# Router logits moved to another PSUM bank, and the tile attention product and its evacuation moved earlier in the slot

A Trainium2 kernel in raw Bass, reviewed for correctness before it was run.

## The reference

~~~python
import numpy as np
import jax
import jax.numpy as jnp
def _softmax(x, axis=-1):
    return jax.nn.softmax(x, axis=axis)
def _gelu(x):
    return jax.nn.gelu(x, approximate=True)
def _silu(x):
    return jax.nn.silu(x)
def _sigmoid(x):
    return jax.nn.sigmoid(x)
def _layernorm(x, axis=-1, eps=1e-05):
    m = jnp.mean(x, axis=axis, keepdims=True)
    v = jnp.var(x, axis=axis, keepdims=True)
    return (x - m) / jnp.sqrt(v + eps)
def _scatter_add(tgt, idx, src, axis=0):
    return tgt.at[idx].add(src)
def _segment_sum(src, seg, n):
    return jax.ops.segment_sum(src, seg, n)
kernel_name = 'mk_adaln_d1_jaxref_r4_191584'
def setup_inputs(seed: int=0):
    np.random.seed(seed)
    _w = jnp.asarray
    def _L0_attn_setup():
        import jax, jax.numpy as jnp
        import numpy as np
        D_MODEL = 256
        N_HEADS = 16
        D_HEAD = D_MODEL // N_HEADS
        EPS = 1e-06
        def _phi(x):
            return jax.nn.elu(x) + 1.0
        key = jax.random.key(seed)
        k1, k2, k3 = jax.random.split(key, 3)
        x = jax.random.normal(k1, (4, 1024, D_MODEL), dtype=jnp.float32)
        s = 1.0 / np.sqrt(D_MODEL)
        w_qkv = jax.random.uniform(k2, (3 * D_MODEL, D_MODEL), minval=-s, maxval=s, dtype=jnp.float32)
        w_out = jax.random.uniform(k3, (D_MODEL, D_MODEL), minval=-s, maxval=s, dtype=jnp.float32)
        return {'x': x, 'w_qkv': w_qkv, 'w_out': w_out}
    _L0_attn_in = _L0_attn_setup()
    def _L0_ffn_setup():
        import math
        import jax, jax.numpy as jnp
        import numpy as np
        D_MODEL = 256
        D_HIDDEN = 512
        N_EXPERTS = 8
        TOP_K = 2
        CAPACITY_FACTOR = 1.25
        def _moe_forward(x, w_router, w_gate, w_down):
            B, T, D = x.shape
            N = B * T
            xf = x.reshape(N, D)
            logits = xf.astype(jnp.float32) @ w_router.T
            gates = jax.nn.softmax(logits, axis=-1)
            topk_gates, topk_idx = jax.lax.top_k(gates, TOP_K)
            expert_mask = jax.nn.one_hot(topk_idx, N_EXPERTS, dtype=jnp.int32).sum(axis=1)
            capacity = math.ceil(N / N_EXPERTS * CAPACITY_FACTOR)
            position_in_expert = jnp.cumsum(expert_mask, axis=0) - 1
            expert_mask = expert_mask * (position_in_expert < capacity)
            keep = jnp.take_along_axis(expert_mask, topk_idx, axis=1) > 0
            topk_gates = topk_gates * keep
            topk_gates = topk_gates / (topk_gates.sum(axis=-1, keepdims=True) + 1e-06)
            hidden = jax.nn.silu(xf @ w_gate.T)
            combine = (topk_gates[:, :, None] * jax.nn.one_hot(topk_idx, N_EXPERTS, dtype=topk_gates.dtype)).sum(axis=1)
            y = jnp.zeros((N, D), dtype=x.dtype)
            for e in range(N_EXPERTS):
                y = y + combine[:, e:e + 1] * (hidden @ w_down[e].T)
            return y.reshape(B, T, D)
        key = jax.random.key(seed)
        k0, k1, k2, k3 = jax.random.split(key, 4)
        B, T = (2, 512)
        x = jax.random.normal(k0, (B, T, D_MODEL), dtype=jnp.float32)
        w_router = jax.random.normal(k1, (N_EXPERTS, D_MODEL), dtype=jnp.float32) * 0.02
        w_gate = jax.random.normal(k2, (D_HIDDEN, D_MODEL), dtype=jnp.float32) * 0.02
        w_down = jax.random.normal(k3, (N_EXPERTS, D_MODEL, D_HIDDEN), dtype=jnp.float32) * 0.02
        return {'x': x, 'w_router': w_router, 'w_gate': w_gate, 'w_down': w_down}
    _L0_ffn_in = _L0_ffn_setup()
    _L0_c = _w((lambda *s: np.random.randn(*s).astype(np.float32) * 0.05)(4, 256))
    _L0_wmod = _w((lambda *s: np.random.randn(*s).astype(np.float32) * 0.05)(256, 6 * 256) * 256 ** (-0.5))
    _d = {'L0_attn_x': _L0_attn_in['x'], 'L0_attn_w_qkv': _L0_attn_in['w_qkv'], 'L0_attn_w_out': _L0_attn_in['w_out'], 'L0_ffn_w_router': _L0_ffn_in['w_router'], 'L0_ffn_w_gate': _L0_ffn_in['w_gate'], 'L0_ffn_w_down': _L0_ffn_in['w_down'], 'L0_c': _L0_c, 'L0_wmod': _L0_wmod}
    _x0 = _d['L0_attn_x']
    _d['L0_attn_x'] = jax.random.normal(jax.random.fold_in(jax.random.key(seed), 1), (4, 2048, 256), dtype=_x0.dtype)
    del _x0
    return _d
def reference(L0_attn_x, L0_attn_w_qkv, L0_attn_w_out, L0_ffn_w_router, L0_ffn_w_gate, L0_ffn_w_down, L0_c, L0_wmod):
    def _L0_attn_ref(x, w_qkv, w_out):
        import jax, jax.numpy as jnp
        import numpy as np
        D_MODEL = 256
        N_HEADS = 16
        D_HEAD = D_MODEL // N_HEADS
        EPS = 1e-06
        def _phi(x):
            return jax.nn.elu(x) + 1.0
        B, L, D = x.shape
        H, dh = (N_HEADS, D_HEAD)
        qkv = jnp.einsum('bld,ed->ble', x, w_qkv)
        qkv = qkv.reshape(B, L, 3, H, dh).transpose(2, 0, 3, 1, 4)
        q, k, v = (_phi(qkv[0]), _phi(qkv[1]), qkv[2])
        qT = q.transpose(2, 0, 1, 3)
        kT = k.transpose(2, 0, 1, 3)
        vT = v.transpose(2, 0, 1, 3)
        S0 = jnp.zeros((B, H, dh, dh), dtype=x.dtype)
        z0 = jnp.zeros((B, H, dh), dtype=x.dtype)
        def step(carry, inp):
            S, z = carry
            q_t, k_t, v_t = inp
            S = S + k_t[..., :, None] * v_t[..., None, :]
            z = z + k_t
            num = jnp.einsum('bhde,bhd->bhe', S, q_t)
            den = jnp.maximum(jnp.sum(z * q_t, axis=-1, keepdims=True), EPS)
            return ((S, z), num / den)
        _, out = jax.lax.scan(step, (S0, z0), (qT, kT, vT))
        out = out.transpose(1, 0, 2, 3).reshape(B, L, D)
        return jnp.einsum('bld,ed->ble', out, w_out)
    def _L0_ffn_ref(x, w_router, w_gate, w_down):
        import math
        import jax, jax.numpy as jnp
        import numpy as np
        D_MODEL = 256
        D_HIDDEN = 512
        N_EXPERTS = 8
        TOP_K = 2
        CAPACITY_FACTOR = 1.25
        def _moe_forward(x, w_router, w_gate, w_down):
            B, T, D = x.shape
            N = B * T
            xf = x.reshape(N, D)
            logits = xf.astype(jnp.float32) @ w_router.T
            gates = jax.nn.softmax(logits, axis=-1)
            topk_gates, topk_idx = jax.lax.top_k(gates, TOP_K)
            expert_mask = jax.nn.one_hot(topk_idx, N_EXPERTS, dtype=jnp.int32).sum(axis=1)
            capacity = math.ceil(N / N_EXPERTS * CAPACITY_FACTOR)
            position_in_expert = jnp.cumsum(expert_mask, axis=0) - 1
            expert_mask = expert_mask * (position_in_expert < capacity)
            keep = jnp.take_along_axis(expert_mask, topk_idx, axis=1) > 0
            topk_gates = topk_gates * keep
            topk_gates = topk_gates / (topk_gates.sum(axis=-1, keepdims=True) + 1e-06)
            hidden = jax.nn.silu(xf @ w_gate.T)
            combine = (topk_gates[:, :, None] * jax.nn.one_hot(topk_idx, N_EXPERTS, dtype=topk_gates.dtype)).sum(axis=1)
            y = jnp.zeros((N, D), dtype=x.dtype)
            for e in range(N_EXPERTS):
                y = y + combine[:, e:e + 1] * (hidden @ w_down[e].T)
            return y.reshape(B, T, D)
        return _moe_forward(x, w_router, w_gate, w_down)
    x = L0_attn_x
    mod = (_silu(L0_c) @ L0_wmod).reshape(L0_c.shape[0], 6, 1, -1)
    sa, ca, ga, sb, cb, gb = (mod[:, 0], mod[:, 1], mod[:, 2], mod[:, 3], mod[:, 4], mod[:, 5])
    ga = (2 * (ga >= 0) - 1) * jnp.maximum(jnp.abs(ga), 0.25)
    gb = (2 * (gb >= 0) - 1) * jnp.maximum(jnp.abs(gb), 0.25)
    h = _layernorm(x, axis=-1) * (1 + ca) + sa
    x = x + ga * _L0_attn_ref(h, L0_attn_w_qkv, L0_attn_w_out)
    h = _layernorm(x, axis=-1) * (1 + cb) + sb
    x = x + gb * _L0_ffn_ref(h, L0_ffn_w_router, L0_ffn_w_gate, L0_ffn_w_down)
    return x
_drawn_inputs = setup_inputs
def setup_inputs(seed=0):
    import zlib
    import numpy as np
    out = dict(_drawn_inputs(seed))
    spreads = {}
    factors = {'L0_attn_w_qkv': 8.0,
     'L0_attn_w_out': 8.0,
     'L0_ffn_w_router': 5.86,
     'L0_ffn_w_gate': 5.214,
     'L0_ffn_w_down': 5.135,
     'L0_c': 4.64,
     'L0_wmod': 4.574}
    for name, (base, spread) in spreads.items():
        noise = np.random.default_rng([zlib.crc32(name.encode()), seed]).standard_normal(out[name].shape)
        drawn = base * np.exp(spread * noise) if base else spread * noise
        out[name] = jnp.asarray(drawn.astype(out[name].dtype))
    for name, factor in factors.items():
        out[name] = (out[name] * factor).astype(out[name].dtype)
    return out
~~~

## The kernel before

This version passed the check below.

Parts that the change does not touch are left out, as marked.

~~~python
from contextlib import ExitStack
import concourse.bass as bass
from concourse import mybir
F32 = mybir.dt.float32
BF16 = mybir.dt.bfloat16
F32R = mybir.dt.float32r
I32 = mybir.dt.int32
ALU = mybir.AluOpType
ACT = mybir.ActivationFunctionType
AX_X = mybir.AxisListType.X
P = 128
D = 256
DC = D // P
H = 16
DH = D // H
HC = H // DC
VW = 32
CH = P // 2
SW = DH + 1
SPLIT = ((0, 0), (0, 1), (1, 0))
BATCH = 4
SEQ = 2048
TOK = BATCH * SEQ
TILES = TOK // P
GT = 4
GROUPS = TILES // GT
GW = GT * P
TPB = SEQ // P
GPB = TPB // GT
E = 8
F = 512
FC = F // P
CAP = 1280
SLOTS = E * CAP
ROW = D + 4 + D
BW = 256
BS = CAP // BW
EARLY = 8
RUN = (0, 1, 2)
PLACED = 6
BIG = 1.0e5
LN_EPS = 1e-5
DEN_EPS = 1e-6
NR = 28
def adaln_block(nc, x, wqkv, wo, wr, wg, wd, c, wmod, out, xe, mod_rows):
    with ExitStack() as ctx:
        def sb(name, shape, dt=F32):
            return ctx.enter_context(nc.sbuf_tensor(name, shape, dt))
        def ps(name):
            return ctx.enter_context(nc.psum_tensor(name, [P, 512], F32))
        def sem(name):
            return ctx.enter_context(nc.semaphore(name))
        X = sb("X", [P, TILES, D])
        QT = sb("QT", [P, 2, DC, GW])
        QM = sb("QM", [P, 2, 2, DC, P])
        KT = sb("KT", [P, 2, DC, GW])
        VA = sb("VA", [P, 2, GT, H, SW])
# ... lines 58 to 62 left out
        EX = sb("EX", [P, 2, GW])
# ... lines 64 to 67 left out
        AK = sb("AK", [P, 2 * D])
# ... lines 69 to 79 left out
        MB = sb("MB", [P, BATCH, 4, D])
# ... lines 81 to 129 left out
        with ExitStack() as attention:
            Sm = attention.enter_context(nc.sbuf_tensor("Sm", [P, 2, H, P], F32))
        QS = sb("QS", [P, 2, FC, BW], F32R)
        KS = sb("KS", [P, 2, DC, BW], F32R)
        VS = sb("VS", [P, 2, DC, BW], F32R)
# ... lines 135 to 156 left out
        WD = [[wq_flat[:, k * 1024:(k + 1) * 1024].rearrange("p (f n) -> p f n", f=FC) for k in range(2)],
# ... lines 158 to 160 left out
        XT = [a.rearrange("p (k c n) -> p k c n", k=2, c=DC)
# ... lines 162 to 166 left out
        PM = ctx.enter_context(nc.psum_tensor("PM", [P, 2, 512], F32))
        PJ, MD = [PJ0[:], PM[:, 0, :]], PM[:, 1, :]
        SCW = ctx.enter_context(nc.psum_tensor("SCW", [P, 4, 512], F32))
        SC = [SCW[:, k, :] for k in range(2)]
        KR, MA = SCW[:, 2, :], SCW[:, 3, :]
        OB = SCW[:, :, 2 * P:2 * P + DC * CH].rearrange("p (b k) (c i) -> p k b c i", k=2, c=DC)
        SB = ps("SB")
        lg_ps = PJ[1][:, P:2 * P].rearrange("p (t w) -> p t w", t=GT)
        pos_sb = SB[:, 2 * P:2 * P + GT * E].rearrange("p (t e) -> p t e", t=GT)
        pos_pj = PJ[1][:, 0:GT * E].rearrange("p (t e) -> p t e", t=GT)
        last_lg = KR[:, 0:GT * 32].rearrange("p (t w) -> p t w", t=GT)
        last_pos = KR[:, 256:256 + GT * E].rearrange("p (t e) -> p t e", t=GT)
        def pos_of(g):
            return last_pos if g == GROUPS - 1 else pos_pj if g == GROUPS - 2 else pos_sb
        x_in = [sem("x_in0"), sem("x_in1")]
        w_in = sem("w_in")
# ... lines 183 to 218 left out
        state_full = sem("state_full")
        state_read = sem("state_read")
        sbd_half = sem("sbd_half")
        sbd_done = sem("sbd_done")
# ... lines 223 to 244 left out
        lgt_full = sem("lgt_full")
        lgt_done = sem("lgt_done")
        lg_full = sem("lg_full")
        taken = sem("taken")
# ... lines 249 to 271 left out
        y_sent = [sem("y_sent0"), sem("y_sent1")]
        stored = sem("stored")
        N_CONST = 13
        block = ctx.enter_context(nc.Block())
        def at_least(eng, s, n):
            if not (isinstance(n, int) and n <= 0):
                eng.wait_ge(s, n)
        def run_slots(slot, early=None):
            for n in range(-8, TILES + 10):
                slot(n // 8, n % 8, n)
                if early and n < 8:
                    early(n + 8)
        def tile_ok(n):
            return 0 <= n < TILES
        def routing(n):
            late = {TILES - 3: "pick", TILES - 2: "place", TILES - 1: "pick", TILES: "place"}
            if n in late:
                return GROUPS - 3 + (n - TILES + 3) // 2, late[n]
            return n // 4 - 2, ("columns", "first", "second", "place")[n % 4]
        def group_ok(n):
            return 0 <= n < GROUPS
        def head(cc, r, s):
            return cc * HC + 2 * r + s
        def lgt_of(g):
            return (PJ[1] if g == GROUPS - 2 else MD)[:, 0:P]
        def part(k):
            return slice(CH * k, CH * k + CH)
        @block.sync
        def _(sp):
            xg = x.rearrange("(g t p) d -> g p t d", t=GT, p=P)
            sp.dma_start(X[:, 0:GT, :], xg[0]).then_inc(x_in[0], 16)
            sp.wait_ge(x_in[0], 16)
            sp.dma_start(wmod_sb[:, :, 2 * D:6 * D], wmod[:, :, 2 * D:6 * D]).then_inc(wm_in[1], 16)
            sp.dma_start(X[:, GT:2 * GT, :], xg[1]).then_inc(x_in[1], 16)
            sp.wait_ge(wr_zero, 1)
            for dst, src in ((w_o[:], wo), (w_r[:, :, 0:E], wr), (w_g_raw, wg)):
                sp.dma_start(dst, src).then_inc(w_in, 16)
            def load_rows_of(g):
                sp.wait_ge(x_in[g % 2], g // 2 * 16)
                sp.dma_start(X[:, g * GT:(g + 1) * GT, :], xg[g]).then_inc(x_in[g % 2], 16)
            for g in range(2, 4):
                load_rows_of(g)
            sp.wait_ge(gate_fix, 5)
            sp.dma_start(mod_rows, mod12.rearrange("p k d -> p (k d)")).then_inc(mb_in, 16)
            sp.wait_ge(mb_in, 16)
            sp.dma_start(MB[:].rearrange("p b k d -> p b (k d)"),
                         mod_rows.unsqueeze(0).to_broadcast([P, BATCH, 4 * D])).then_inc(mb_in, 16)
            for g in range(4, EARLY):
                load_rows_of(g)
            def leave(g):
# ... lines 322 to 325 left out
                if g % GPB < 2:
                    at_least(sp, sent[k], g // 2 * 128)
                    sp.dma_start(Hrow[:, k, :, D + 4:ROW],
                                 MB[:, g // GPB, 3, :].unsqueeze(1).to_broadcast([P, GT, D])).then_inc(gb_in[k], 16)
            sp.wait_ge(w_lo, 1)
            sp.wait_ge(mb_in, 32)
            for g in range(GROUPS):
                leave(g)
                if group_ok(g + EARLY):
                    load_rows_of(g + EARLY)
            def load_wd(ep, k, n):
# ... lines 337 to 347 left out
            def load_rows(ep, s, n):
                S = ep * (2 * BS) + s
# ... lines 350 to 363 left out
        def _(pool):
# ... lines 365 to 398 left out
            def slot_(it, j, n):
                T = it * 8 + j
                G = it * 2 + j // 4
                gn, q, gp, tp = n // 4, j % 4, (j // 4) % 2, j % 2
                leaving = q < 2 and group_ok(gn - 3)
                def departure(g):
                    at_least(pool, rested, g)
                    pool.wait_ge(gb_in[g % 2], 16 * (g // GPB + 1))
                    pool.wait_ge(route, NR * g + NR)
# ... lines 408 to 418 left out
                def modulate():
# ... lines 420 to 423 left out
                    if gn >= 3 and q == 2:
                        pool.wait_ge(sent[hp], 128 * ((it - 1) if gp == 0 else it))
                    if q == 2:
                        number(gn - 1)
# ... lines 428 to 531 left out
            def give_back(ep, s, n):
                S = ep * (2 * BS) + s
# ... lines 534 to 557 left out
        def _(act):
# ... lines 559 to 579 left out
            def stage1_transposed(G, cidx):
                N = G + 1
                act.wait_ge(pj_full, 8 * N + cidx + 1)
                at_least(act, h_lo, 2 * (N - 1) + cidx + 1)
                b = N // 4
                act.activation(hT_raw[:, cidx, :], PJ[cidx][:], ACT.Identity, scale=saca[:, DC + cidx, b:b + 1],
                               bias=saca[:, cidx, b:b + 1]).then_inc(h_raw, 1)
            def stage1_hi(G, cidx):
                N = G + 1
                act.wait_ge(h_raw, 2 * N + cidx + 1)
                act.activation(hT[:, 0, cidx, :], hT_raw[:, cidx, :], ACT.Copy).then_inc(h_hi, 1)
            def stage1_qk(G, m, npar, n_next):
                N = G + 1
# ... lines 593 to 595 left out
                if n_next >= 2:
                    act.wait_ge(av_done, 4 * (N - 1))
                dst = KT if m < 2 else QT
                act.activation(EX[:, m % 2, :], PJ[m % 2][:], ACT.Exp)
                act.activation(dst[:, npar, m % 2, :], PJ[m % 2][:], ACT.Relu).then_inc(pj_read, 1)
            def normalise(dst, t, xt, rs, nb, s_ready):
                act.activation(dst, X[:, xt, :], ACT.Identity,
# ... lines 603 to 609 left out
            def last_norm(t):
                act.wait_ge(rstd2, GROUPS - 1 + (1 if t < GT - 1 else 2))
                act.wait_ge(pj_full, 8 * (GROUPS - 1) + 2)
                normalise(N1[:, t, :], t, (GROUPS - 1) * GT + t, rs2, nb2, n2_ready)
            def columns_scaled(cidx, cols, full):
                act.wait_ge(h2t_full, full)
                act.wait_ge(col2_done, 1)
                act.activation(h2T[:, cidx, cols], PJ[cidx][:, cols], ACT.Identity,
                               scale=saca2[:, DC + cidx:DC + cidx + 1],
                               bias=saca2[:, cidx:cidx + 1]).then_inc(h2t_done, 1)
            def rows_kept(g, half):
# ... lines 621 to 623 left out
                act.activation(Hrow[:, g % 2, 2 * half:2 * half + 2, 0:D],
                               PJ[half * late][:].rearrange("p (t d) -> p t d", t=2), ACT.Copy).then_inc(rows_out, 1)
            def weights(g):
                act.wait_ge(route, NR * g + 8)
# ... lines 628 to 647 left out
            def ln1_norm(G, gl):
                L = G + 2
# ... lines 650 to 654 left out
            def logits_kept(g):
                act.wait_ge(lgt_full, g + 1)
                act.activation(lgT[:], lgt_of(g), ACT.Copy).then_inc(lgt_done, 1)
            def take(dst, src, s_full, g):
                act.wait_ge(s_full, g + 1)
# ... lines 660 to 668 left out
            def columns_and_keys(n):
                c0, c1 = (0 if tile_ok(n - 1) else D), (2 * D if tile_ok(n + 1) else D)
                act.wait_ge(ak_full, n + 2)
                at_least(act, op_full, n - 1)
                at_least(act, state_full, n + 1 if tile_ok(n) else n)
                act.activation(AK[:, c0:c1], MD[:, c0:c1], ACT.Copy).then_inc(ak_done, 1)
            def stage1_v(G, u, npar, n_next):
                N = G + 1
# ... lines 677 to 679 left out
                act.activation(VA[:, npar, 2 * u:2 * u + 2, :, 0:DH],
                               PJ[u][:].rearrange("p (t h e) -> p t h e", t=2, h=H),
                               ACT.Copy).then_inc(pj_read, 1)
            def slot_(it, j, n):
                T, G = n, n // 4
                gn, q, gp = n // 4, n % 4, (n // 4) % 2
                npar, nx = 1 - gp, n // 4 + 1
                if n >= TILES:
                    if n == TILES:
                        last_group()
                    return
                stage1 = group_ok(nx)
                g, step = routing(n)
                routed = group_ok(g)
                if n == TILES - 1:
                    logits_kept(g)
                if routed and step in ("first", "pick"):
                    take(lg, lg_ps[:, :, 0:E], lg_full, g)
                if tile_ok(n) and tile_ok(n + 1) and q == 0:
                    next_tile_queries(n)
                if n >= -1:
                    columns_and_keys(n)
                if routed and step == "columns":
                    for k, cidx in enumerate((1, 0) if g < GROUPS - 2 else (0, 1)):
                        act.wait_ge(h2t_full, 2 * g + k + 1)
                        if g >= 1:
                            act.wait_ge(lg_full, g)
                        act.activation(h2T[:, cidx, :], PJ[cidx][:], ACT.Copy).then_inc(h2t_done, 1)
                if n == -1:
                    act.wait_ge(dve_setup, 2)
                    next_tile_queries(n)
                if stage1:
                    if q == 1:
                        stage1_qk(G, 0, npar, nx)
                    elif q == 2:
                        stage1_qk(G, 2, npar, nx)
                    elif q == 3:
                        stage1_v(G, 0, npar, nx)
                if n == TILES - 2:
                    act.wait_ge(lg_full, GROUPS - 2)
                    for cidx in range(DC):
                        columns_scaled(cidx, slice(0, GW), 2 * (GROUPS - 2) + cidx + 1)
                if n == TILES - 1:
                    rows_kept(GROUPS - 2, 0)
                if stage1 and q == 0:
                    stage1_transposed(G, 0)
                if tile_ok(n):
                    act.wait_ge(av_done, T + 1)
                    at_least(act, on_full, T)
                    act.activation(OTs[:].rearrange("p b c k i -> p k b c i"), OB, ACT.Copy
                                   ).then_inc(ot_done, 1)
                if routed and step == "columns":
                    logits_kept(g)
                if stage1 and q == 0:
                    stage1_hi(G, 0)
                    stage1_transposed(G, 1)
                    stage1_hi(G, 1)
                if tile_ok(n) and tile_ok(n + 1) and q != 0:
                    next_tile_queries(n)
                if group_ok(gn - 1) and q == 1:
                    ln2_norm(G, gn)
                if n == TILES - 1:
                    rows_kept(GROUPS - 2, 1)
                if q == 3 and group_ok(gn + 2):
                    ln1_norm(G, gn + 2)
                if stage1:
                    if q == 1:
                        stage1_qk(G, 1, npar, nx)
                    elif q == 2:
                        stage1_qk(G, 3, npar, nx)
                    elif q == 3:
                        stage1_v(G, 1, npar, nx)
                if routed and (step == "second" or step == "pick"):
                    weights(g)
            act.wait_ge(dve_setup, 1)
            run_slots(slot_, early)
            def hidden(ep, s, n):
                S = ep * (2 * BS) + s
# ... lines 758 to 767 left out
            def slots_hi(ep, s, n):
                S = ep * (2 * BS) + s
                act.wait_ge(xt_full, S + 1)
                if n >= 2:
                    act.wait_ge(gate_full, 2 * (S - 1))
                act.activation(XT[s % 2][:, 0].rearrange("p c n -> p (c n)"), PJ[s % 2][:],
                               ACT.Copy).then_inc(xt_hi, 1)
            def down_hi(ep, k, n):
# ... lines 776 to 779 left out
            def step_b(ep, s, n, last):
                if not (last and s >= 2 * BS - 2):
                    slots_hi(*((ep, s + 2) if s + 2 < 2 * BS else (ep + 1, s + 2 - 2 * BS)), n + 2)
                if not (last and s == 2 * BS - 1):
                    e1, s1 = (ep, s + 1) if s + 1 < 2 * BS else (ep + 1, 0)
                    hidden(e1, s1, n + 1)
                if s % BS == 1 and not (last and s >= BS):
                    down_hi(*((ep, 1, n // 10) if s < BS else (ep + 1, 0, 1)))
            down_hi(0, 0, 0)
            for s in range(2):
# ... lines 790 to 799 left out
        def _(dve):
# ... lines 801 to 840 left out
            def masked_scores(T):
                dve.wait_ge(sc_full, T + 1)
                at_least(dve, av_done, T - 1)
                if T == 0:
                    dve.wait_ge(dve_setup, 5)
# ... lines 846 to 850 left out
            def normalise_heads(T, first, second):
                on = MD.rearrange("p (h w) -> p h w", h=H)
                dve.wait_ge(on_full, T + 1)
                dve.tensor_scalar(den[:].unsqueeze(2), on[:, :, DH:DH + 1], DEN_EPS, None, ALU.max).then_inc(den_done, 1)
# ... lines 855 to 858 left out
                dve.wait_ge(rden_done, T + 1)
                at_least(dve, ak_full, T + 1)
                dve.tensor_tensor(An[:], on[:, :, 0:DH], rden[:].unsqueeze(2).to_broadcast([P, H, DH]),
                                  ALU.mult).then_inc(an_done, 1)
            def state_at(m):
                return Sbd[:, m % 4].rearrange("p c s w -> p (c s) w")[:, :, 0:SW]
            def state(n, first, second):
                t = n + 1
# ... lines 867 to 871 left out
                dve.tensor_tensor(Snew[:], PM[:, :, 0:DC * 2 * SW].rearrange("p k (h w) -> p k h w", h=DC * 2),
                                  headmask[:].unsqueeze(1).to_broadcast([P, 2, DC * 2, SW]), ALU.mult
                                  ).then_inc(state_read, 1)
                first()
                dve.wait_ge(state_read, t + 1)
                dve.tensor_tensor(state_at(2 * t + 1), state_at(2 * t), Snew[:, 0], ALU.add).then_inc(sbd_half, 1)
                second()
# ... lines 879 to 883 left out
            def phi(G, m, npar):
                N = G + 1
# ... lines 886 to 896 left out
            def ln1_stats(G, gp):
                L = G + 2
# ... lines 899 to 984 left out
            def add_out(T):
                xt = X[:, T, :]
                dve.wait_ge(op_full, T + 1)
                at_least(dve, x1_done, T)
                dve.tensor_tensor(xt, xt, SB[:, 0:D], ALU.add).then_inc(x1_done, 1)
            def row_stats(T):
                dve.wait_ge(x1_done, T + 1)
# ... lines 992 to 1012 left out
            def slot_(it, j, n):
                T, G = n, n // 4
# ... lines 1015 to 1139 left out
        def _(pe):
# ... lines 1141 to 1166 left out
            def scores(T):
# ... lines 1168 to 1170 left out
                pe.wait_ge(q_masked, 2 * T + 2)
                at_least(pe, ot_done, T)
                for cc in range(DC):
                    for k in range(2):
                        for r in range(4):
                            rows = slice(32 * r, 32 * r + 32)
                            last = mm(SCW[part(k), r, cc * P:(cc + 1) * P],
                                      KT[rows, gp, cc, q * P + CH * k:q * P + CH * k + CH],
                                      QM[rows, T % 2, :, cc, part(k)], start=True, stop=True, skip_group_check=True)
                last.then_inc(scores_run if q in RUN else sc_full, 1)
            def columns_and_keys(n):
                at_least(pe, state_read, n + 1 if tile_ok(n) else n)
                if tile_ok(n - 1):
                    pe.wait_ge(an_done, n)
                    a = An[:].rearrange("p h e -> p (h e)")
                    for cc in range(DC):
                        last = pe.transpose(MD[:, cc * P:(cc + 1) * P], a[:, cc * P:(cc + 1) * P], ident[:])
                if tile_ok(n + 1):
                    t = n + 1
                    pe.wait_ge(phi_done, 4 * (t // 4) + 2)
                    at_least(pe, ak_done, n + 1)
                    for cc in range(DC):
                        last = pe.transpose(MD[:, D + cc * P:D + (cc + 1) * P],
                                            KT[:, (t // 4) % 2, cc, (t % 4) * P:(t % 4 + 1) * P], ident[:])
                last.then_inc(ak_full, 1)
            def from_state(T):
# ... lines 1197 to 1211 left out
                if q in RUN:
                    last.then_inc(sc_full, 1)
            def from_tile(T):
                q, gp = T % 4, (T // 4) % 2
                if q % 2 == 0:
# ... lines 1217 to 1227 left out
            def add_to_state(n, g, routed, step):
# ... lines 1229 to 1233 left out
                N = n // 4 + 1
                if n >= 0:
                    if n % 4 == 0:
                        pe.wait_ge(pj_read, 6 * (n // 4) + 6)
                    elif group_ok(N):
                        if n % 4 == 1:
                            pe.wait_ge(h_raw, 2 * N + 2)
                        else:
                            pe.wait_ge(pj_read, 6 * N + 2 * (n % 4) - 2)
                    if routed and step == "columns":
                        pe.wait_ge(h2t_done, 2 * g + (1 if g < GROUPS - 2 else 2))
                    if routed and step in ("first", "pick"):
                        pe.wait_ge(taken, g + 1)
                    if n == TILES - 2:
                        pe.wait_ge(h2t_done, 2 * (GROUPS - 2) + 2)
                else:
                    pe.wait_ge(pj_read, 4)
                for cc in range(DC):
                    for k in range(2):
                        for r in range(4):
                            h = head(cc, r, 0)
                            last = mm(PM[32 * r:32 * r + 32, k, cc * 2 * SW:(cc + 1) * 2 * SW],
                                      Kn[part(k), cc * P + 32 * r:cc * P + 32 * r + 32],
                                      VA[part(k), gp, q, h:h + 2, :].rearrange("p s w -> p (s w)"),
                                      start=True, stop=True, skip_group_check=True)
                last.then_inc(state_full, 1)
            def head_rows(T):
                pe.wait_ge(ot_done, T + 1)
                pe.wait_ge(state_read, min(T + 2, TILES))
                g, step = routing(T)
                if group_ok(g) and step == "columns":
                    pe.wait_ge(lgt_done, g + 1)
                for i in range(4):
                    cc, b = i // 2, i % 2
                    last = pe.transpose(MD[:, i * P:(i + 1) * P], OTs[:, b, cc].rearrange("p k i -> p (k i)"), ident[:])
                last.then_inc(on_full, 1)
            def out_product(T):
                if T % TPB == 0:
                    pe.wait_ge(w_og_done, T // TPB + 1)
                pe.wait_ge(ak_done, T + 3)
                at_least(pe, x1_done, T)
                g, step = routing(T + 1)
                if group_ok(g) and step == "place" and g < GROUPS - 2:
                    pe.wait_ge(route, NR * g + 15)
                for cc in range(DC):
                    last = mm(SB[:, 0:D], ATs[:, cc, :], w_ogs[T // TPB % 2][:, cc, :], start=(cc == 0), stop=(cc == DC - 1))
                last.then_inc(op_full, 1)
            def stage1_transposes(G, gn, cidx):
                N = G + 1
                if cidx == 0:
                    pe.wait_ge(n1_ready, 4 * N + 4)
                    at_least(pe, pj_read, 6 * N)
                    if group_ok(gn - 2):
                        pe.wait_ge(h2t_done, 2 * (G - 2) + 2)
                elif G >= 0:
                    pe.wait_ge(state_read, 4 * G + 2)
                for t in range(GT):
                    last = pe.transpose(PJ[cidx][:, t * P:(t + 1) * P], N1[:, t, cidx * P:(cidx + 1) * P], ident[:])
                last.then_inc(pj_full, 1)
            def stage1_qk(G, m):
                N = G + 1
# ... lines 1295 to 1301 left out
                for i, (hp, wp) in enumerate(SPLIT):
                    for cc in range(DC):
                        if m == 0 and hp == 1:
                            pe.wait_ge(h_lo, 2 * N + cc + 1)
                        last = mm(PJ[m % 2][:], w_qkv[:, wp, cc, (m + 2) % 4 * P:((m + 2) % 4 + 1) * P], hT[:, hp, cc, :],
                                  start=(cc + i == 0), stop=(cc == DC - 1 and i == len(SPLIT) - 1))
                last.then_inc(pj_full, 1)
            def stage1_v(G, u):
                N = G + 1
                pe.wait_ge(pj_read, 6 * N + 3 + u)
                for t in range(2):
                    for cc in range(DC):
                        for i, (hp, wp) in enumerate(SPLIT):
                            last = mm(PJ[u][:, t * D:(t + 1) * D],
                                      hT[:, hp, cc, (2 * u + t) * P:(2 * u + t + 1) * P],
                                      w_qkv[:, wp, cc, 2 * D:3 * D], start=(cc + i == 0),
                                      stop=(cc == DC - 1 and i == len(SPLIT) - 1))
                last.then_inc(pj_full, 1)
            def h2_transposes(g, gn):
                if g >= GROUPS - 2:
                    pe.wait_ge(n2_ready, 4 * g + 4)
                else:
                    pe.wait_ge(h2_done, 4 * g + 4)
                if 1 <= g < GROUPS - 2:
                    pe.wait_ge(route, NR * (g - 1) + 15)
                if group_ok(gn) and g < GROUPS - 2:
                    pe.wait_ge(pj_read, 6 * gn + 6)
                else:
                    pe.wait_ge(h2t_done, 2 * g)
                if g == GROUPS - 2:
                    pe.wait_ge(col2_done, 1)
                for cc in (1, 0) if g < GROUPS - 2 else (0, 1):
                    for t in range(GT):
                        row = N2 if g == GROUPS - 2 else Hrow[:, g % 2]
                        last = pe.transpose(PJ[cc][:, t * P:(t + 1) * P], row[:, t, cc * P:(cc + 1) * P], ident[:])
                    last.then_inc(h2t_full, 1)
            def second_columns():
                pe.wait_ge(mb_in, 32)
                pe.wait_ge(h2t_done, 2 * (GROUPS - 2))
                pe.wait_ge(pj_read, 6 * GROUPS)
                for m in range(2 * DC):
                    last = pe.transpose(PJ[0][:, m * P:(m + 1) * P],
                                        MB[:, BATCH - 1, 1 + m // DC, (m % DC) * P:(m % DC + 1) * P], ident[:])
                last.then_inc(col2_full, 1)
            def logits(g):
                pe.wait_ge(state_read, TILES if g == GROUPS - 2 else 4 * g + 10)
                pe.wait_ge(h2t_done, 2 * g + 2)
                for cc in range(DC):
                    for t in range(GT):
                        last = mm(lgt_of(g)[32 * t:32 * t + 32, :], w_r[:, cc, :], h2T[:, cc, t * P:(t + 1) * P],
                                  start=(cc == 0), stop=(cc == DC - 1), skip_group_check=True)
                last.then_inc(lgt_full, 1)
            def logit_rows(g, gn):
                pe.wait_ge(lgt_done, g + 1)
                if group_ok(gn + 1):
                    pe.wait_ge(h_raw, 2 * (gn + 1) + 2)
                pe.transpose(PJ[1][:, P:2 * P], lgT[:], ident[:]).then_inc(lg_full, 1)
            def rows_back(g, half):
                late = g - GROUPS + 2
                pe.wait_ge(h2t_done, 2 * g + 2 + 2 * late)
                if late == 0:
                    at_least(pe, rows_out, half)
                for t in (2 * half, 2 * half + 1):
                    for cc in range(DC):
                        last = pe.transpose(PJ[half * late][:, (t % 2) * D + cc * P:(t % 2) * D + (cc + 1) * P],
                                            h2T[:, cc, t * P:(t + 1) * P], ident[:])
                last.then_inc(back_full, 1)
            def last_columns(t0, t1):
                pe.wait_ge(n2_ready, 4 * (GROUPS - 1) + t1)
                pe.wait_ge(rows_out, 2)
                pe.wait_ge(route, NR * (GROUPS - 2) + 15)
                for cc in range(DC):
                    for t in range(t0, t1):
                        last = pe.transpose(PJ[cc][:, t * P:(t + 1) * P], N1[:, t, cc * P:(cc + 1) * P], ident[:])
                    last.then_inc(h2t_full, 1)
            def last_logits(t0, t1):
                pe.wait_ge(ot_done, TILES)
                pe.wait_ge(h2t_done, 2 * GROUPS + (0 if t0 == 0 else 2))
                for t in range(t0, t1):
                    for cc in range(DC):
# ... lines 1382 to 1399 left out
            def positions(g, gn):
                pe.wait_ge(route, NR * g + 13)
                if g < GROUPS - 2:
                    pe.wait_ge(x1_done, 4 * gn + (3 if g < GROUPS - 3 else 2) - 1)
                elif g == GROUPS - 2:
                    pe.wait_ge(taken, g + 1)
# ... lines 1406 to 1412 left out
            def slot_(it, j, n):
                G, gn, q = n // 4, n // 4, n % 4
                stage1 = group_ok(gn + 1)
                g, step = routing(n)
                routed = group_ok(g)
                if n >= TILES:
                    if n == TILES:
                        last_group()
                    return
                if tile_ok(n):
                    if n > 0:
                        scores(n)
                    if q in RUN:
                        from_state(n)
                if routed and step in ("first", "pick"):
                    logit_rows(g, gn)
                if n >= -1:
                    columns_and_keys(n)
                if n == TILES - 3:
                    second_columns()
                if routed and step == "columns":
                    h2_transposes(g, gn)
                if stage1:
                    if q == 1:
                        stage1_qk(G, 0)
                    elif q == 2:
                        stage1_qk(G, 2)
                    elif q == 3:
                        stage1_v(G, 0)
                if routed and step == "place":
                    positions(g, gn)
                if n == TILES - 2:
                    h2_transposes(GROUPS - 2, gn)
                if n == TILES - 1:
                    rows_back(GROUPS - 2, 0)
                if tile_ok(n) and q not in RUN:
                    from_state(n)
                if q == 0 and tile_ok(n - 1):
                    out_product(n - 1)
                if n >= -1 and tile_ok(n + 1):
                    add_to_state(n, g, routed, step)
                if stage1 and q == 0:
                    stage1_transposes(G, gn, 0)
                if tile_ok(n):
                    from_tile(n)
                if routed and step == "columns":
                    logits(g)
                if n == -1:
                    scores(0)
                if stage1 and q == 0:
                    stage1_transposes(G, gn, 1)
                if q > 0 and tile_ok(n - 1):
                    out_product(n - 1)
                if tile_ok(n):
                    head_rows(n)
                if stage1 and q > 0 and n >= -1:
                    pe.wait_ge(state_read, n + 2)
                if stage1:
                    if q == 1:
                        if group_ok(gn - 2):
                            pe.wait_ge(taken, G - 2 + 1)
                        stage1_qk(G, 1)
                    elif q == 2:
                        stage1_qk(G, 3)
                    elif q == 3:
                        stage1_v(G, 1)
                if n == TILES - 2:
                    logits(GROUPS - 2)
                if n == TILES - 1:
# ... lines 1482 to 1487 left out
            pe.wait_ge(rested, GROUPS)
            spin(SB, 100)
            def slot_columns(ep, s, n):
                S, par = ep * (2 * BS) + s, s % 2
# ... lines 1492 to 1494 left out
                for cc in range(DC):
                    for a in range(2):
                        last = pe.transpose(PJ[par][:, cc * BW + a * P:cc * BW + (a + 1) * P],
                                            Xr[s % BS][:, a, cc * P:(cc + 1) * P], ident[:])
                last.then_inc(xt_full, 1)
# ... lines 1500 to 1512 left out
            def down(ep, s, n):
# ... lines 1514 to 1519 left out
                for a in range(2):
                    for f in range(FC):
                        for i, (hp, wp) in enumerate(SPLIT):
                            last = mm(((MA, KR), (MD, SB))[par][a][:, 0:D], hid[par][hp][:, f, a * P:(a + 1) * P],
                                      WD[k][wp][:, f, :], start=(f + i == 0),
                                      stop=(f == FC - 1 and i == len(SPLIT) - 1))
                    last.then_inc(y_full, 1)
            def step_b(ep, s, n, last):
                for ahead, part in ((2, slot_columns), (1, gate)):
                    if not (last and s + ahead >= 2 * BS):
                        part(*((ep, s + ahead) if s + ahead < 2 * BS else (ep + 1, s + ahead - 2 * BS)), n + ahead)
                down(ep, s, n)
            slot_columns(0, 0, 0)
# ... lines 1533 to 1541 left out
def kernel(L0_attn_x, L0_attn_w_qkv, L0_attn_w_out, L0_ffn_w_router, L0_ffn_w_gate, L0_ffn_w_down, L0_c, L0_wmod):
# ... lines 1543 to 1545 left out
    def chunked(a):
        a = np.asarray(a)
        return np.ascontiguousarray(a.reshape(DC, P, -1).transpose(1, 0, 2))
    wdn = np.asarray(L0_ffn_w_down).transpose(0, 2, 1).reshape(E, FC, P, D).transpose(0, 2, 1, 3)
    arrays = {
# ... lines 1551 to 1560 left out
    ins = [nc.dram_tensor(k, a.shape, F32, kind="ExternalInput").ap() for k, a in arrays.items()]
    out = nc.dram_tensor("out", (TOK, D), F32, kind="ExternalOutput").ap()
    xe = nc.dram_tensor("slot_rows", (SLOTS, ROW), F32, kind="Internal").ap()
    mod_rows = nc.dram_tensor("mod_rows", (BATCH, 4 * D), F32, kind="Internal").ap()
    adaln_block(nc, *ins, out, xe, mod_rows)
    r = run_bass_kernel_spmd(nc, [arrays], core_ids=[0])
    return np.asarray(r.results[0]["out"]).reshape(BATCH, SEQ, D)
~~~

## The change

The change shortens the serial chain in the first slot of each group. Router logits for groups before the last two move from the `MD` half of `PM` to the unused columns 384 to 511 of `SB`, so the logits no longer wait for the state read and `head_rows` no longer waits for the logits to be copied out. `from_tile` is issued before `add_to_state`, and ScalarE evacuates `OB` before the next group's first transposed columns, so `OTs` and the head transposes are ready sooner.

~~~diff
--- before.py
+++ after.py
@@ -292,9 +292,9 @@
             return 0 <= n < GROUPS
         def head(cc, r, s):
             return cc * HC + 2 * r + s
         def lgt_of(g):
-            return (PJ[1] if g == GROUPS - 2 else MD)[:, 0:P]
+            return PJ[1][:, 0:P] if g == GROUPS - 2 else SB[:, 3 * P:4 * P]
         def part(k):
             return slice(CH * k, CH * k + CH)
         @block.sync
         def _(sp):
@@ -720,15 +720,15 @@
                     for cidx in range(DC):
                         columns_scaled(cidx, slice(0, GW), 2 * (GROUPS - 2) + cidx + 1)
                 if n == TILES - 1:
                     rows_kept(GROUPS - 2, 0)
-                if stage1 and q == 0:
-                    stage1_transposed(G, 0)
                 if tile_ok(n):
                     act.wait_ge(av_done, T + 1)
                     at_least(act, on_full, T)
                     act.activation(OTs[:].rearrange("p b c k i -> p k b c i"), OB, ACT.Copy
                                    ).then_inc(ot_done, 1)
+                if stage1 and q == 0:
+                    stage1_transposed(G, 0)
                 if routed and step == "columns":
                     logits_kept(g)
                 if stage1 and q == 0:
                     stage1_hi(G, 0)
@@ -1259,11 +1259,8 @@
                 last.then_inc(state_full, 1)
             def head_rows(T):
                 pe.wait_ge(ot_done, T + 1)
                 pe.wait_ge(state_read, min(T + 2, TILES))
-                g, step = routing(T)
-                if group_ok(g) and step == "columns":
-                    pe.wait_ge(lgt_done, g + 1)
                 for i in range(4):
                     cc, b = i // 2, i % 2
                     last = pe.transpose(MD[:, i * P:(i + 1) * P], OTs[:, b, cc].rearrange("p k i -> p (k i)"), ident[:])
                 last.then_inc(on_full, 1)
@@ -1343,9 +1340,12 @@
                     last = pe.transpose(PJ[0][:, m * P:(m + 1) * P],
                                         MB[:, BATCH - 1, 1 + m // DC, (m % DC) * P:(m % DC + 1) * P], ident[:])
                 last.then_inc(col2_full, 1)
             def logits(g):
-                pe.wait_ge(state_read, TILES if g == GROUPS - 2 else 4 * g + 10)
+                if g == GROUPS - 2:
+                    pe.wait_ge(state_read, TILES)
+                else:
+                    at_least(pe, lgt_done, g)
                 pe.wait_ge(h2t_done, 2 * g + 2)
                 for cc in range(DC):
                     for t in range(GT):
                         last = mm(lgt_of(g)[32 * t:32 * t + 32, :], w_r[:, cc, :], h2T[:, cc, t * P:(t + 1) * P],
@@ -1448,14 +1448,14 @@
                 if tile_ok(n) and q not in RUN:
                     from_state(n)
                 if q == 0 and tile_ok(n - 1):
                     out_product(n - 1)
+                if tile_ok(n):
+                    from_tile(n)
                 if n >= -1 and tile_ok(n + 1):
                     add_to_state(n, g, routed, step)
                 if stage1 and q == 0:
                     stage1_transposes(G, gn, 0)
-                if tile_ok(n):
-                    from_tile(n)
                 if routed and step == "columns":
                     logits(g)
                 if n == -1:
                     scores(0)
~~~

## The check

The check is the build for the chip, then a run in the instruction-level simulator with its race detector on. The run must end, and the outputs must be finite and agree with the reference within bounds. The ways it can end:

A. it passes
B. a data race: two accesses to the same memory (SBUF, PSUM or DRAM) that nothing orders, a PSUM bank conflict among them
C. a semaphore race: a wait that different increments can meet, or an increment or clear that is not ordered with a wait and can change what the wait sees
D. deadlock or hang: instructions wait on each other for ever, whether the build finds the cycle, the simulator stops, or the run times out
E. NaN or inf turns up in an output or on the way
F. wrong values: finite, but they differ from the reference by more than the check allows
G. a read of memory that was never written or still holds another tile's data, or an access out of bounds
H. the build refuses the kernel: no space, an operand or instruction that the hardware rules do not allow, or a check of the builder such as low-precision accumulation
I. the chip stops the program with an error

## The review, before the run

**Where logits now live.** For g = 0..13, `lgt_of(g)` is `SB[:, 3 * P:4 * P]`. Bank `SB` also holds `SB[:, 0:D]` (out product) and `pos_sb` (columns 256 to 287). The columns are disjoint, but the bank and all four quadrants are shared. The Trainium skill's PSUM page says two engines may not touch one bank and quadrant at once, even on different columns, reads included.

The kernel already follows that rule. `positions` waits `x1_done` for the newest `add_out` before writing only columns 256 to 287. `out_product` waits `route, NR * g + 15` before writing only columns 0 to 255.

**Readers and writers of `SB` at n = 8, g = 0, step "columns".**
- PE runs `out_product(7)` in this slot, because q == 0. It waits `x1_done` >= 7, which means `add_out(6)`, and then raises `op_full` to 8.
- That releases DVE's `add_out(7)`, which reads `SB[:, 0:D]` and raises `x1_done` to 8.
- PE goes on to `from_tile(8)`, `add_to_state(8)`, `stage1_transposes(2, 2, 0)` and `logits(0)`, which writes `SB[:, 384:512]`.
- `logits(0)` needs `x1_done` >= 8. Its waits are `lgt_done` >= 0 (skipped) and `h2t_done` >= 2.

Possible indirect orderings:
- `h2t_done` comes from ScalarE copies of `PJ`. The ScalarE work before them waits only for `op_full` >= n - 1 = 7, so it does not cover `add_out(7)`.
- The visible waits of `add_to_state` are `pj_read` 18 and `h2t_done` 1. Neither involves `x1_done`.
- `stage1_transposes` waits `n1_ready`, `pj_read` and `h2t_done`, none of them tied to this `add_out`.
- `from_tile` must wait for DVE's masked scores of tile 8. That covers `add_out(7)` only if DVE runs `add_out(n-1)` before `masked_scores(n)` when q == 0. At q > 0 `out_product(n-1)` follows `from_tile(n)`, so `add_out` must come later there. The DVE slot is not shown, but the same order at q == 0 is likely.

The old `state_read, 4 * g + 10` wait protected `MD`. Its replacement protects only the previous logits, not the new bank's other reader. ScalarE's `logits_kept` reading `SB` beside `add_out` is the same hazard between ScalarE and VectorE. It recurs at n = 8, 12, ..., 60.

**Later `SB` writers are safe.** `out_product(n)` in slot n+1 follows `logit_rows`, which waits `lgt_done` g+1, and itself waits `x1_done` >= n. Positions of g-1 were read before `out_product(n-2)` passed its `route` wait.

**`MD` is safe.** Logits no longer use it, so dropping the `lgt_done` wait in `head_rows` is sound. The `state_read` wait there remains.

**`from_tile` before `add_to_state`.** A deadlock needs DVE to run `state(n)` before `masked_scores(n)`. At q == 3 `from_state` already precedes `add_to_state` and shares the score banks, which points to masked scores first. `av_done` used to imply the state update for t = n+1 and now implies t = n. For reuse of `VA` at a group's end, t = 4(N-1)-1 is enough.

**ScalarE reorder is safe.** The `OTs` copy waits `av_done` n+1, whose PE predecessor `out_product(n-1)` needs `ak_done` n+2, raised earlier in the ScalarE slot. `on_full` n comes from the previous slot. `stage1_transposed` still follows its own `pj_full`.

**`PJ[1]` is safe.** `stage1_transposes(..., 1)` still waits `state_read, 4 * G + 2`. At g = 14 logits keep `PJ[1]` and `state_read, TILES`.

**`lgT` is safe.** ScalarE waits `lg_full` g before the next columns, hence before overwriting it.

**Accumulation and shapes.** Every logits group opens and closes in PE program order, with no out product or positions group open in `SB`. 128 columns end exactly at 512. Values and dtypes are unchanged.

**Least trusted place:** `logits(g)` writing `SB` after `out_product(n-1)` with no `x1_done` wait.

Chances: A 22%, B 65%, C 2%, D 6%, E 1%, F 2%, G 1%, H 1%, I 0%.

Forecast: B.

## The result

The version failed with a data race.

~~~text
PsumBankConflict: PSUM bank conflict (core 0): DVE READ(SB) and the earlier PE WRITE(SB) both use PSUM bank 7, partitions 0-31, and nothing orders them: the earlier instruction is PE instruction #1017 and engine DVE is only synchronized with PE instructions through #1008. Two engines may not access one 2048-byte PSUM bank within the same 32-partition quadrant at the same time, reads included and whether or not their bytes overlap (here partitions 0-31 on PE and 0-127 on DVE): the bank is one single-ported RAM per partition and the hardware does not arbitrate. On trn2 the NEFF runs to completion and NRT reports TRAINIUM_NC_ERROR_TYPE_PSUM_COLLISION (NRT_EXEC_COMPLETED_WITH_ERR, code 1004), a colliding read can return corrupted data and a colliding Activation or DVE write is mostly dropped; measured for every pairing of a PE write, an Activation read or write and a DVE read or write in one block, clean across quadrants and across banks. Order the two with a semaphore wait, or put them on different banks. (neuron-cc's scheduler fences such pairs, in a pass concourse does not run; Tile serializes the accesses to each PSUM bank.)
Prior Instruction I-8929 :  PE Matmult out=[dt.float32@SB_set+384:[[512, 32], [1, 128]]] in=[dt.float32@h2T_set+512:[[1024, 128], [1, 128]], dt.float32@w_r_set+32:[[64, 128], [1, 32]]] start_tensor_calc=False stop_tensor_calc=True tile_size=(128, 32) tile_position=(0, 0) 
Current Instruction I-4281 : DVE TensorTensor wait:S[x1_done]>=7 out=[dt.float32@X_set+1792:[[16384, 128], [1, 256]]] in=[dt.float32@X_set+1792:[[16384, 128], [1, 256]], dt.float32@SB_set:[[512, 128], [1, 256]]] op=AluOpType.add  update:S[x1_done]++1
~~~

## The repair

A later version passed the same check. Against the failing version:

~~~diff
--- before.py
+++ after.py
@@ -287,19 +287,19 @@
             late = {TILES - 3: "pick", TILES - 2: "place", TILES - 1: "pick", TILES: "place"}
             if n in late:
                 return GROUPS - 3 + (n - TILES + 3) // 2, late[n]
             return n // 4 - 2, ("columns", "first", "second", "place")[n % 4]
         def group_ok(n):
             return 0 <= n < GROUPS
         def head(cc, r, s):
             return cc * HC + 2 * r + s
         def lgt_of(g):
-            return PJ[1][:, 0:P] if g == GROUPS - 2 else SB[:, 3 * P:4 * P]
+            return (PJ[1] if g == GROUPS - 2 else MD)[:, 0:P]
         def part(k):
             return slice(CH * k, CH * k + CH)
         @block.sync
         def _(sp):
             xg = x.rearrange("(g t p) d -> g p t d", t=GT, p=P)
             sp.dma_start(X[:, 0:GT, :], xg[0]).then_inc(x_in[0], 16)
             sp.wait_ge(x_in[0], 16)
             sp.dma_start(wmod_sb[:, :, 2 * D:6 * D], wmod[:, :, 2 * D:6 * D]).then_inc(wm_in[1], 16)
             sp.dma_start(X[:, GT:2 * GT, :], xg[1]).then_inc(x_in[1], 16)
@@ -1254,18 +1254,21 @@
                             h = head(cc, r, 0)
                             last = mm(PM[32 * r:32 * r + 32, k, cc * 2 * SW:(cc + 1) * 2 * SW],
                                       Kn[part(k), cc * P + 32 * r:cc * P + 32 * r + 32],
                                       VA[part(k), gp, q, h:h + 2, :].rearrange("p s w -> p (s w)"),
                                       start=True, stop=True, skip_group_check=True)
                 last.then_inc(state_full, 1)
             def head_rows(T):
                 pe.wait_ge(ot_done, T + 1)
                 pe.wait_ge(state_read, min(T + 2, TILES))
+                g, step = routing(T)
+                if group_ok(g) and step == "columns":
+                    pe.wait_ge(lgt_done, g + 1)
                 for i in range(4):
                     cc, b = i // 2, i % 2
                     last = pe.transpose(MD[:, i * P:(i + 1) * P], OTs[:, b, cc].rearrange("p k i -> p (k i)"), ident[:])
                 last.then_inc(on_full, 1)
             def out_product(T):
                 if T % TPB == 0:
                     pe.wait_ge(w_og_done, T // TPB + 1)
                 pe.wait_ge(ak_done, T + 3)
                 at_least(pe, x1_done, T)
@@ -1335,22 +1338,19 @@
             def second_columns():
                 pe.wait_ge(mb_in, 32)
                 pe.wait_ge(h2t_done, 2 * (GROUPS - 2))
                 pe.wait_ge(pj_read, 6 * GROUPS)
                 for m in range(2 * DC):
                     last = pe.transpose(PJ[0][:, m * P:(m + 1) * P],
                                         MB[:, BATCH - 1, 1 + m // DC, (m % DC) * P:(m % DC + 1) * P], ident[:])
                 last.then_inc(col2_full, 1)
             def logits(g):
-                if g == GROUPS - 2:
-                    pe.wait_ge(state_read, TILES)
-                else:
-                    at_least(pe, lgt_done, g)
+                pe.wait_ge(state_read, TILES if g == GROUPS - 2 else 4 * g + 10)
                 pe.wait_ge(h2t_done, 2 * g + 2)
                 for cc in range(DC):
                     for t in range(GT):
                         last = mm(lgt_of(g)[32 * t:32 * t + 32, :], w_r[:, cc, :], h2T[:, cc, t * P:(t + 1) * P],
                                   start=(cc == 0), stop=(cc == DC - 1), skip_group_check=True)
                 last.then_inc(lgt_full, 1)
             def logit_rows(g, gn):
                 pe.wait_ge(lgt_done, g + 1)
                 if group_ok(gn + 1):
~~~

## Which parts matter

Each of these was run through the same check:

- only the part of the repair at lines 296 to 296 (from `return PJ[1][:, 0:P] if g == GROUPS - 2 else SB[:, 3 * P:4 * P]`) of the failing version: failed with a data race ("PsumBankConflict: PSUM bank conflict (core 0): DVE READ(PM) and the earlier PE WRITE(PM) both use PSUM bank 2, partitions 0-31, and nothing orders them: the earlier instruction is PE instruction #1017 and engine DVE is only synchronized with PE instructions through #1008. Two engines may not access one 2048-byte PSUM bank within the same 32-partition quadrant at the same time, reads included and whether or not their bytes overlap (here partitions 0-31 on PE and 0-127 on DVE): the bank is one single-ported RAM per partition and the hardware does not arbit")
- only the part of the repair at lines 1263 to 1263 (from `for i in range(4):`) of the failing version: failed with a data race, as before
- only the part of the repair at lines 1344 to 1347 (from `if g == GROUPS - 2:`) of the failing version: failed with a data race, as before
- the repair without its part at lines 296 to 296 (from `return PJ[1][:, 0:P] if g == GROUPS - 2 else SB[:, 3 * P:4 * P]`) of the failing version: failed with a data race, as before
- the repair without its part at lines 1263 to 1263 (from `for i in range(4):`) of the failing version: failed with a data race ("PsumBankConflict: PSUM bank conflict (core 0): Activation READ(PM) and the earlier PE WRITE(PM) both use PSUM bank 2, partitions 0-31, and nothing orders them: the earlier instruction is PE instruction #1028 and engine Activation is only synchronized with PE instructions through #1020. Two engines may not access one 2048-byte PSUM bank within the same 32-partition quadrant at the same time, reads included and whether or not their bytes overlap (here partitions 0-127 on PE and 0-127 on Activation): the bank is one single-ported RAM per partition and the h")
- the repair without its part at lines 1344 to 1347 (from `if g == GROUPS - 2:`) of the failing version: failed with a data race ("PsumBankConflict: PSUM bank conflict (core 0): DVE READ(PM) and the earlier PE WRITE(PM) both use PSUM bank 2, partitions 0-31, and nothing orders them: the earlier instruction is PE instruction #1017 and engine DVE is only synchronized with PE instructions through #1008. Two engines may not access one 2048-byte PSUM bank within the same 32-partition quadrant at the same time, reads included and whether or not their bytes overlap (here partitions 0-31 on PE and 0-127 on DVE): the bank is one single-ported RAM per partition and the hardware does not arbit")

## Why

**The fault.** The new `lgt_of(g)` returns `SB[:, 3 * P:4 * P]` for all groups except `GROUPS - 2`. That puts `logits(g)` in the bank holding the output product, which DVE reads in `add_out`: `dve.tensor_tensor(xt, xt, SB[:, 0:D], ALU.add)`. Columns 384 to 511 and 0 to 255 are disjoint, but the rule is per bank and quadrant. No wait in `logits` orders the two.

**The trip.** The DVE instruction carries `S[x1_done]>=7` and writes at `X_set+1792`, which is 7 × 256, so it is `add_out(7)`. `out_product(7)` is issued in slot 8, and before the logits, because 8 % 4 = 0. `routing(8)` gives group 0, step "columns", so the same slot runs `logits(0)`. The PE instruction reads `h2T_set+512` and `w_r_set+32` at tile position (0, 0), which is cc = 1, t = 0, the fifth matmul of `logits(0)`.

PE has waited only for `x1_done` >= 7, in `out_product(7)`. For `logits(0)`, `at_least(pe, lgt_done, g)` with g = 0 emits nothing. `h2t_done` >= 2 comes from ScalarE copies out of `PJ`. Nothing asks for `x1_done` >= 8.

**The tool's numbers.** If #1017 is the fifth logits matmul, the first is #1013. The four `stage1_transposes` are #1009 to #1012, and #1008 is the last matmul of `add_to_state`, which raises `state_full`. So DVE's last synchronisation with PE before `add_out(7)` is that point, past `out_product(7)` and `from_tile(8)` but before the logits.

A run of parts confirms the numbering. Without the `head_rows` wait, ScalarE is synchronised through #1020, the last logits matmul, and collides with #1028. Four transposes of `stage1_transposes(G, gn, 1)` and four of `head_rows` end exactly there.

**The repair.** All three parts are needed, since dropping any one fails.
- Line 296 returns the logits to `MD`, which removes the pair in `SB`. Without it the check fails as before. The old `state_read` wait therefore does not cover `add_out(7)`.
- `pe.wait_ge(state_read, ... 4 * g + 10)` guards `MD`. `state(8)` has t = 9, and its read of `PM[:, :, 0:DC * 2 * SW]` brings `state_read` to 10. Without this wait, a DVE read of `PM` collides with #1017. The read is synchronised through #1008, which fits that `Snew` read.
- `pe.wait_ge(lgt_done, g + 1)` in `head_rows` keeps PE from writing `MD` while ScalarE's `logits_kept` reads it.

The first part removes the reported pair. The other two restore the orderings that `MD` needs. This is a cure, because each sharing that the runs reported is either gone or held by a semaphore.

The moved `from_tile` and the moved `OTs` copy stay in the version that passed, so they do not cause the failure by themselves. No run moves the logits without them.

**Not settled.** A smaller repair might keep `SB` and put `pe.wait_ge(x1_done, 4 * g + 8)` in `logits` for g < `GROUPS - 2` (not run). Whether it could deadlock depends on DVE lines left out above. No run shows whether ScalarE's read of `SB` in `logits_kept` would also have been reported against `add_out`.

## On a chip

Yes, when the two accesses overlap in time: the Trainium skill's PSUM page says the hardware does not arbitrate such a pair, raises a collision error while the run still goes to its end, and can give the reader wrong data. Here the reader is `add_out`, so the residual rows in `X` could be corrupted. No chip run is shown, so how often the two would overlap is open.

## The review in hindsight

The forecast was right, in letter, place and trip. The deciding step was to list every user of bank `SB` in slot 8 and compare values: `out_product(7)` needs only `x1_done` >= 7, while "`logits(0)` needs `x1_done` >= 8" and its waits are `lgt_done` >= 0 and `h2t_done` >= 2. The tool reports exactly that pair, with `S[x1_done]>=7` on the DVE side.

One link was left as likely: that DVE runs `add_out(7)` after the masked scores of tile 8, so that `from_tile(8)` does not cover it. The DVE slot is among the lines left out, so it could not be read off. The tool's #1008 supports the guess, since it is the last matmul of `add_to_state`, after `from_tile(8)`.

The remark that the old `state_read` wait protected `MD` and that the new wait does nothing for the other reader of `SB` also held. The run with that wait restored but the logits still in `SB` failed as before. No real flaw shows.

## What to carry to other kernels

When a PSUM result is moved to free columns of another bank, list every engine that reads or writes any column of that bank in the same quadrants, and find the semaphore value that orders each one against the new writer and against the engine that reads the moved result. Waits that guarded the old bank need not cover the new one: here the old `state_read` wait, put back with the logits still in `SB`, failed as before. When the result goes back to its old bank, check each wait that was dropped with the move: here both had to go back with it, as the runs of parts show.
